# A change to a kernel

A Trainium2 kernel in raw Bass. Each change is traced through the code before it is run; then its result is given, and at the end why.

## The inputs

From the reference program:

~~~python
kernel_name = 'mk_adj_preln_d1_adj_r2_b7f4cd'
_drawn_inputs = setup_inputs
def setup_inputs(seed: int=0):
    np.random.seed(seed)
    _w = jnp.asarray
    def _rec_inputs():
        import jax
        import jax.numpy as jnp
        _gk = jax.random.key(seed)
        x = -0.0005207 + 1.001 * jax.random.normal(jax.random.fold_in(_gk, 1), (4096, 128), jnp.float32)
        _a = jax.random.bernoulli(jax.random.fold_in(_gk, 2), 0.00195312, (4096, 4096))
        _a = jnp.logical_or(_a, jnp.swapaxes(_a, -1, -2))
        _a = jnp.logical_or(_a, jnp.eye(4096, dtype=bool))
        _af = _a.astype(jnp.float32)
        adj = _af
        return (x, adj)
    x, adj = _rec_inputs()
    def _L0_gnn_setup():
        import jax, jax.numpy as jnp
        import numpy as np
        N = 4096
        EMB = 128
        EDGE_P = 0.004
        LN_EPS = 1e-05
        def _layernorm(h, g, b):
            mu = jnp.mean(h, axis=-1, keepdims=True)
            var = jnp.mean(jnp.square(h - mu), axis=-1, keepdims=True)
            return (h - mu) * jax.lax.rsqrt(var + LN_EPS) * g + b
        key = jax.random.key(seed)
        ks = jax.random.split(key, 10)
        x = jax.random.normal(ks[0], (N, EMB), dtype=jnp.float32)
        adj = (jax.random.uniform(ks[1], (N, N)) < EDGE_P).astype(jnp.float32)
        adj = jnp.fill_diagonal(adj, 1.0, inplace=False)
        s = 1.0 / np.sqrt(EMB)
        W1 = jax.random.normal(ks[2], (EMB, EMB), dtype=jnp.float32) * s
        b1 = jax.random.normal(ks[3], (EMB,), dtype=jnp.float32) * s
        W2 = jax.random.normal(ks[4], (EMB, EMB), dtype=jnp.float32) * s
        b2 = jax.random.normal(ks[5], (EMB,), dtype=jnp.float32) * s
        W3 = jax.random.normal(ks[6], (EMB, EMB), dtype=jnp.float32) * s
        b3 = jax.random.normal(ks[7], (EMB,), dtype=jnp.float32) * s
        ones = jnp.ones((EMB,), jnp.float32)
        zeros = jnp.zeros((EMB,), jnp.float32)
        return {'x': x, 'adj': adj, 'W1': W1, 'b1': b1, 'W2': W2, 'b2': b2, 'W3': W3, 'b3': b3, 'g1': ones, 'be1': zeros, 'g2': ones, 'be2': zeros, 'g3': ones, 'be3': zeros}
    _L0_gnn_all = _L0_gnn_setup()
    _L0_gnn_in = {k: v for k, v in _L0_gnn_all.items() if k in ('W1', 'b1', 'W2', 'b2', 'W3', 'b3', 'g1', 'be1', 'g2', 'be2', 'g3', 'be3')}
    del _L0_gnn_all
    return {'x': x, 'adj': adj, 'L0_gnn_W1': _L0_gnn_in['W1'], 'L0_gnn_b1': _L0_gnn_in['b1'], 'L0_gnn_W2': _L0_gnn_in['W2'], 'L0_gnn_b2': _L0_gnn_in['b2'], 'L0_gnn_W3': _L0_gnn_in['W3'], 'L0_gnn_b3': _L0_gnn_in['b3'], 'L0_gnn_g1': _L0_gnn_in['g1'], 'L0_gnn_be1': _L0_gnn_in['be1'], 'L0_gnn_g2': _L0_gnn_in['g2'], 'L0_gnn_be2': _L0_gnn_in['be2'], 'L0_gnn_g3': _L0_gnn_in['g3'], 'L0_gnn_be3': _L0_gnn_in['be3']}
def setup_inputs(seed=0):
    import zlib
    import numpy as np
    out = dict(_drawn_inputs(seed))
    spreads = {'L0_gnn_g1': (1.0, 0.2),
     'L0_gnn_be1': (0.0, 0.1),
     'L0_gnn_g2': (1.0, 0.2),
     'L0_gnn_be2': (0.0, 0.1),
     'L0_gnn_g3': (1.0, 0.2),
     'L0_gnn_be3': (0.0, 0.1)}
    factors = {}
    for name, (base, spread) in spreads.items():
        noise = np.random.default_rng([zlib.crc32(name.encode()), seed]).standard_normal(out[name].shape)
        drawn = base * np.exp(spread * noise) if base else spread * noise
        out[name] = jnp.asarray(drawn.astype(out[name].dtype))
    for name, factor in factors.items():
        out[name] = (out[name] * factor).astype(out[name].dtype)
    return out
~~~

## The kernel

This version passes the check below. Parts that the changes do not touch are left out, as marked.

~~~python
from contextlib import ExitStack
import concourse.bass as bass
from concourse import mybir
# ... lines 4 to 10 stand in the diff
AX = mybir.AxisListType
P = 128
N = 4096
E = 128
T = N // P
CW = 512
NC = N // CW
TC = CW // P
# ... lines 19 to 44 stand in the diff
LAST = 2 * NC
PACE, N_LAG, H_LAG = 12, 29, 33
WIDE = 4
FIRST_AT = [0] * NA + [(q - NA + 1) * T for q in range(NA, NC)]
FIRST_AT += [(NC - NA + max(WIDE, q - NC + 1)) * T for q in range(NC, LAST)]
FIRST_AT += [FIRST_AT[-1] + max(2, q - LAST + 1) * T for q in range(LAST, len(ITEMS))]
BACK_AT = []
# ... lines 52 to 56 left out
RUNS = [[0]]
for _q in range(1, LAST):
# ... lines 59 to 72 stand in the diff
    return i * len(STEPS[stage]) + (1 + T * sum(len(STEPS[s]) for s in range(stage)))
def after(stage, i, step):
    return tile_begins(stage, i) + (STEPS[stage].index(step) + 1)
def general_sync(nc, sp, m):
# ... lines 77 to 84 stand in the diff
                sp.wait_ge(m.step, after(stage, i, "result"))
                sp.dma_start(m.out[bass.ts(i, P), :], m.result[:, :]).then_inc(m.stored, 16)
    sp.wait_ge(m.stored, 16 * T)
def general_tensor(nc, pe, m):
# ... lines 89 to 95 stand in the diff
                last.then_inc(m.step, 1)
                pe.wait_ge(m.step, after(stage, i, "rowT_copied"))
# ... lines 98 to 107 left out
def general_scalar(nc, act, m):
    for stage in range(LAYERS + 1):
        with act.Fori(0, T) as i:
            if stage:
# ... lines 112 to 114 left out
                last.then_inc(m.step, 1)
            if stage < LAYERS:
                act.wait_ge(m.step, after(stage, i, "n_transposed"))
                nc.scalar.activation(m.nT[:, :], m.bank[1][:, 0:P], ACT.Copy).then_inc(m.step, 1)
# ... lines 119 to 124 stand in the diff
            nc.gpsimd.tensor_tensor(m.rstd[:, :], m.var[:, :], m.mhalf[:, 0:1], ALU.pow).then_inc(m.step, 1)
def general_vector(nc, dve, m):
    def carry():
        nc.vector.memset(m.carrier[:, :], 0.0)
    nc.vector.memset(m.eps[:, :], EPS).then_inc(m.step, 1)
    for stage in range(LAYERS + 1):
        with dve.Fori(0, T) as i:
            def then(ins, step):
                ins.then_inc(m.step, 1)
                dve.wait_ge(m.step, after(stage, i, step))
            if stage:
                dve.wait_ge(m.step, after(stage, i, "summed"))
                carry()
                then(nc.vector.tensor_copy(m.dinv_i[:, :], m.dinv[:, bass.ds(i, 1)]), "dinv_fetched")
                carry()
                then(nc.vector.tensor_copy(m.res_i[:, :], m.res[:, bass.ds(i, 1), :]), "residual_fetched")
                then(nc.vector.tensor_scalar(m.y[:, :], m.bank[0][:, 0:E], m.dinv_i[:, :], 0.0, ALU.mult, ALU.max),
                     "scaled")
# ... lines 143 to 151 stand in the diff
            then(nc.vector.bn_aggr(m.mv[:, :], m.st[:, :]), "moments")
            dve.wait_ge(m.step, after(stage, i, "rstd"))
# ... lines 154 to 171 left out
                then(nc.vector.tensor_tensor(m.result[:, :], m.n[:, :], m.xt[:, :], ALU.add), "result")
def build(nc, x, adj, w, b, g, be, out):
    x_v = x.rearrange("(t p) e -> p t e", p=P)
    out_v = out.rearrange("(t p) e -> p t e", p=P)
    adj_v = adj.rearrange("(t p) n -> t p n", p=P)
    ctx = ExitStack()
    with ctx:
        def sb(name, shape, dt):
            return ctx.enter_context(nc.sbuf_tensor(name, shape, dt))
# ... lines 181 to 200 stand in the diff
        dinv_out = sb("dinv_out", [P, T], FP32)
        mhalf = sb("mhalf", [P, TC], FP32)
        ones = sb("ones", [P, 1], FP32)
# ... lines 204 to 207 left out
        st = sb("st", [P, TC, 6], FP32)
        mv = sb("mv", [P, 2, TC, 2], FP32)
        vare = sb("vare", [P, 2, TC], FP32)
        rstd = sb("rstd", [P, 2, TC], FP32)
# ... lines 212 to 225 stand in the diff
            return ap.rearrange("p (t e) -> p t e", e=E)
        x_in = [sem(f"x_in{i}") for i in range(XPARTS)]
        params_in = sem("params_in")
        x_again = sem("x_again")
        slot_in = [sem(f"slot_in{i}") for i in range(SLOTS)]
        ident_0 = sem("ident_0")
        ident_ok = sem("ident_ok")
# ... lines 233 to 238 stand in the diff
        stat0 = sem("stat0")
# ... lines 240 to 253 stand in the diff
        y_ok = sem("y_ok")
# ... lines 255 to 262 left out
        nT_ok = sem("nT_ok")
        h_ps = sem("h_ps")
        h_ok = sem("h_ok")
        hi_ok = sem("hi_ok")
        lo_ok = sem("lo_ok")
        xb_ok = sem("xb_ok")
        ev_step = sem("ev_step")
        ev_ps = sem("ev_ps")
        clean_ok = sem("clean_ok")
        out_done = sem("out_done")
        class General:
# ... lines 274 to 290 stand in the diff
        m.row_in = sem("general_row_in")
        m.x_in = sem("general_x_in")
        m.stored = sem("general_stored")
        def unless_clean(eng):
            eng.wait_ge(clean_ok, 1)
            verdict = eng.alloc_register()
            eng.reg_load(verdict, clean[0:1, 0:1])
            return eng.If_eq(verdict, 0)
# ... lines 299 to 314 stand in the diff
                sp.dma_start(out_v[:, t0:t0 + nt, :], nres[:, t0:t0 + nt, :]).then_inc(out_done, 16)
            sp.wait_ge(out_done, 16 * (len(ITEMS) - LAST))
# ... lines 317 to 319 left out
        def _(pool):
            steps = [0]
            def chain(ins):
                steps[0] += 1
                ins.then_inc(pool_step, 1)
# ... lines 325 to 330 stand in the diff
                                    base=0, pattern=[[-1, P]], channel_multiplier=1).then_inc(ident_ok, 1)
            pool.wait_ge(ident_ok, 1)
            def rstd_of_x(i):
                pool.wait_ge(mv0_ok, i + 1)
                chain(nc.gpsimd.tensor_scalar(var0[:, :], mv0[:, :, 1], EPS, None, ALU.add))
                nc.gpsimd.tensor_tensor(rstd0[:, i * TC:(i + 1) * TC], var0[:, :], mhalf[:, :],
                                        ALU.pow).then_inc(rstd0_ok, 1)
            rstd_of_x(0)
# ... lines 339 to 345 stand in the diff
                                        ALU.mult).then_inc(dinv_ok, 1)
            nc.gpsimd.tensor_scalar(dinv_out[:, :], dinv[:, :], 1.0 / HS_SCALE, None, ALU.mult).then_inc(dout_ok, 1)
            def shift(q):
                l, _, t0, nt = ITEMS[q]
                pool.wait_ge(zg_ok, q + 1)
                nc.gpsimd.tensor_tensor(nres[:, t0:t0 + nt, :], tiles(yb[:, q % 2, :])[:, 0:nt, :],
                                        be_bc[:, l:l + 1, :].to_broadcast([P, nt, E]), ALU.add).then_inc(n_ok, 1)
# ... lines 353 to 358 stand in the diff
                pool.wait_ge(mv_ok, q + 1)
# ... lines 360 to 373 left out
        def _(act):
            tx = T // XPARTS
            for i in range(XPARTS):
                act.dma_start(x_sb[:, i * tx:(i + 1) * tx, :], x_v[:, i * tx:(i + 1) * tx, :]).then_inc(x_in[i], 16)
                if i == 0:
                    for l in range(LAYERS):
                        act.dma_start(w_sb[:, l, :], w[l]).then_inc(params_in, 16)
                        act.dma_start(b_bc[:, l, :], b[l].partition_broadcast(P)).then_inc(params_in, 16)
# ... lines 382 to 427 stand in the diff
            def standardise(q):
                act.wait_ge(rstd_ok, q + 1)
                y = tiles(yb[:, q % 2, :])
                for t in range(TC):
                    last = nc.scalar.activation(y[:, t, :], y[:, t, :], ACT.Identity, bias=nmr[:, q % 2, t:t + 1],
                                                scale=rstd[:, q % 2, t:t + 1])
# ... lines 434 to 448 stand in the diff
                ahead = 2 if run[0] == 0 else 1
                for q in run[:ahead]:
# ... lines 451 to 466 left out
                general_scalar(nc, act, m)
# ... lines 468 to 482 stand in the diff
                for t in range(TC):
                    last = nc.vector.bn_stats(st0[:, t, :], x_sb[:, i * TC + t, :])
# ... lines 485 to 492 left out
                for t in range(TC):
# ... lines 494 to 535 stand in the diff
                l, bk, t0, nt = ITEMS[q]
# ... lines 537 to 560 left out
            def gain(q):
                l, _, _, nt = ITEMS[q]
# ... lines 563 to 565 left out
            def result(q):
                _, _, t0, nt = ITEMS[q]
# ... lines 568 to 576 left out
                nc.vector.tensor_tensor(nres[:, t0:t0 + nt, :], y[:, 0:nt, :], xb[:, t0:t0 + nt, :],
                                        ALU.add).then_inc(n_ok, 1)
# ... lines 579 to 585 stand in the diff
                hs = hs_of[l + 1]
                dve.wait_ge(h_ok, q + 1)
                dve.wait_ge(hi_ok, q + 1)
# ... lines 589 to 600 stand in the diff
                    if q - 2 in run:
                        bias(q - 2)
                    if q - 1 in run:
# ... lines 604 to 668 stand in the diff
                for t in range(nt):
# ... lines 670 to 672 left out
            def transpose_n(q):
                _, bk, t0, nt = ITEMS[q]
# ... lines 675 to 678 left out
            def project(q):
# ... lines 680 to 710 stand in the diff
                accumulate(qs, k)
                for _ in qs:
                    g += 1
# ... lines 714 to 723 stand in the diff
                pe.wait_ge(lo_ok, e + 1)
# ... lines 725 to 727 left out
                if e < WIDE:
# ... lines 729 to 734 stand in the diff
                if k % TC == 0:
# ... lines 736 to 747 stand in the diff
# ... lines 748 to 769 left out
~~~

## The check

Each version is built for the chip and then run in the instruction-level simulator with its race detector on. The run must end, and the outputs must be finite and agree with the reference within bounds. A version can fail by a data race, a semaphore race, a deadlock, NaN or inf, wrong values, a read of memory that it has not written, or a refusal by the build. The simulator fills memory that was never written with NaN and refuses most reads of bytes that still belong to an earlier tile.

## Change 1, to the kernel above

~~~diff
--- before.py
+++ after.py
@@ -4,7 +4,6 @@
 FP32 = mybir.dt.float32
 FP16 = mybir.dt.float16
 FP8 = mybir.dt.float8e4
-FP8W = mybir.dt.float8e5
 I32 = mybir.dt.int32
 ALU = mybir.AluOpType
 ACT = mybir.ActivationFunctionType
@@ -19,26 +18,32 @@
 LAYERS = 3
 EPS = 1e-5
 HS_SCALE = 4096.0
+ACT_SHARE = ("act", "dve", "act", "dve", "act")
 UNIT = 2048
-UPB = N // UNIT
-UNITS = T * UPB
 SLOTS = 4
+UPPER = [(k, c, min(UNIT, N - c)) for k in range(T) for c in range(k * P, N, UNIT)]
+UPPER_OF = [[u for u, (kk, _, _) in enumerate(UPPER) if kk == k] for k in range(T)]
+LUNIT = 1024
+LSLOTS = 2
+LOWER = [(k, c, min(LUNIT, k * P - c)) for k in range(T) for c in range(0, k * P, LUNIT)]
+PARTS = 16
 NA = 6
-PRO_BANK, SYM_BANK = 6, 7
 XPARTS = 4
-DIGITS = 8
-GROUPS = []
-_used = DIGITS + 1
+USES, USES_OF = [("xT", 0, 0, "act"), ("h1", 0, 0, "dve")], []
+_mirrors = 0
 for _k in range(T):
-    _need = _k // TC + 1
-    if _used + _need > DIGITS:
-        GROUPS.append([])
-        _used = 0
-    GROUPS[-1].append((_k, _used))
-    _used += _need
-GROUP_ENDS = {g[-1][0]: n for n, g in enumerate(GROUPS)}
-GROUP_STARTS = {g[0][0]: n for n, g in enumerate(GROUPS)}
-FIRST_DIGIT = {k: d for g in GROUPS for k, d in g}
+    _first = len(USES)
+    for _j in range(0, _k, TC):
+        USES.append(("mirror", _j, min(TC, _k - _j), ACT_SHARE[_mirrors % len(ACT_SHARE)]))
+        _mirrors += 1
+    if _k // TC + 1 < NC:
+        if _k % TC == 1:
+            USES.insert(_first, ("xT", _k // TC + 1, 0, "act"))
+        if _k % TC == 2:
+            USES.insert(_first, ("h1", _k // TC + 1, 0, "dve"))
+    USES_OF.append(list(range(_first, len(USES))))
+def reads(engine, use):
+    return sum(u[3] == engine for u in USES[:use + 1])
 ITEMS = [(l, c, c * TC, TC) for l in range(LAYERS) for c in range(NC)]
 _l, _c, _t, _n = ITEMS.pop()
 ITEMS += [(_l, _c, _t, _n // 2), (_l, _c - 2, _t + _n // 2, _n // 2)]
@@ -59,14 +64,17 @@
     if BACK_AT[_q] > BACK_AT[_q - 1] + H_LAG:
         RUNS.append([])
     RUNS[-1].append(_q)
-EV_EXACT = 0
-EV_SYM = EV_EXACT + UNITS
-EV_LO = EV_SYM + len(GROUPS)
+EV_UPPER = 0
+EV_LOWER = EV_UPPER + len(UPPER)
+EV_DIAG = EV_LOWER + len(LOWER)
+EV_LO = EV_DIAG + NC
 EV_END = EV_LO + LAYERS * T
+VERIFY_STEP, VERIFY_RUN, VERIFY_LAST = 1, [18, 4, 4, 2], 7
+DIAG_AT = FIRST_AT[NC + WIDE] - T + 6
 _NORM = ["y", "stats", "moments", "variance", "rstd", "centred"]
 _NEXT = ["n_transposed", "nT_copied", "projected", "h", "h_kept", "h_scaled", "hs_stored"]
 _LAYER = ["row_transposed", "rowT_copied", "summed", "dinv_fetched", "residual_fetched", "scaled"]
-STEPS = ([["dinv_fetched"] + _NORM + ["n"] + _NEXT]
+STEPS = ([["row_summed", "dinv_found", "dinv_kept"] + _NORM + ["n"] + _NEXT]
          + [_LAYER + _NORM + ["gained", "n"] + _NEXT] * (LAYERS - 1)
          + [_LAYER + _NORM + ["gained", "n", "result"]])
 def tile_begins(stage, i):
@@ -77,8 +85,7 @@
     for stage in range(LAYERS + 1):
         with sp.Fori(0, T) as i:
             sp.wait_ge(m.step, tile_begins(stage, i))
-            if stage:
-                sp.dma_start(m.row[:, :], m.adj[bass.ts(i, P), :]).then_inc(m.row_in, 16)
+            sp.dma_start(m.row[:, :], m.adj[bass.ts(i, P), :]).then_inc(m.row_in, 16)
             if stage in (0, LAYERS):
                 sp.dma_start(m.xt[:, :], m.x[bass.ts(i, P), :]).then_inc(m.x_in, 16)
             if stage == LAYERS:
@@ -89,7 +96,7 @@
     for stage in range(LAYERS + 1):
         with pe.Fori(0, T) as i:
             if stage:
-                pe.wait_ge(m.row_in, (i + (stage - 1) * T + 1) * 16)
+                pe.wait_ge(m.row_in, (i + (stage * T + 1)) * 16)
                 for k in range(T):
                     last = nc.tensor.transpose(m.bank[k // TC][:, (k % TC) * P:(k % TC + 1) * P],
                                                m.row[:, k * P:(k + 1) * P], m.ident[:, :])
@@ -119,6 +126,9 @@
 def general_pool(nc, pool, m):
     for stage in range(LAYERS + 1):
         with pool.Fori(0, T) as i:
+            if stage == 0:
+                pool.wait_ge(m.step, after(stage, i, "row_summed"))
+                nc.gpsimd.tensor_tensor(m.dinv_i[:, :], m.rowsum_i[:, :], m.mhalf[:, 0:1], ALU.pow).then_inc(m.step, 1)
             pool.wait_ge(m.step, after(stage, i, "moments"))
             nc.gpsimd.tensor_tensor(m.var[:, :], m.mv[:, 1:2], m.eps[:, :], ALU.add).then_inc(m.step, 1)
             pool.wait_ge(m.step, after(stage, i, "variance"))
@@ -143,9 +153,12 @@
                 then(nc.vector.tensor_tensor(m.y[:, :], m.y[:, :], m.res_i[:, :], ALU.add), "y")
             else:
                 dve.wait_ge(m.x_in, (i + 1) * 16)
+                dve.wait_ge(m.row_in, (i + 1) * 16)
                 dve.wait_ge(m.step, tile_begins(stage, i))
+                then(nc.vector.tensor_reduce(m.rowsum_i[:, :], m.row[:, :], AX.X, ALU.add), "row_summed")
+                dve.wait_ge(m.step, after(stage, i, "dinv_found"))
                 carry()
-                then(nc.vector.tensor_copy(m.dinv_i[:, :], m.dinv[:, bass.ds(i, 1)]), "dinv_fetched")
+                then(nc.vector.tensor_copy(m.dinv[:, bass.ds(i, 1)], m.dinv_i[:, :]), "dinv_kept")
                 then(nc.vector.tensor_copy(m.y[:, :], m.xt[:, :]), "y")
             then(nc.vector.bn_stats(m.st[:, :], m.y[:, :]), "stats")
             carry()
@@ -181,20 +194,17 @@
         def sem(name):
             return ctx.enter_context(nc.semaphore(name))
         adj8 = sb("adj8", [P, T, N], FP8)
-        stage = sb("stage", [P, SLOTS * UNIT], FP32)
+        room = sb("room", [P, SLOTS * UNIT + UNIT // 2], FP32)
         nres = sb("nres", [P, T, E], FP32)
         hs_a = sb("hs_a", [P, T, 2, E], FP16)
         ident = sb("ident", [P, P], FP32)
-        wplus = sb("wplus", [P, DIGITS, P], FP8W)
-        wminus = sb("wminus", [P, DIGITS, P], FP8W)
-        zeros = sb("zeros", [P, P], FP8W)
+        ident8 = sb("ident8", [P, P], FP8)
         w_sb = sb("w_sb", [P, LAYERS, E], FP32)
         b_bc = sb("b_bc", [P, LAYERS, E], FP32)
         g_bc = sb("g_bc", [P, LAYERS, E], FP32)
         be_bc = sb("be_bc", [P, LAYERS, E], FP32)
-        junk = sb("junk", [P, 2, UNIT], FP8)
         evidence = sb("evidence", [P, EV_END], FP32)
-        rs_part = sb("rs_part", [P, T, UPB], FP32)
+        rs_part = sb("rs_part", [P, T, PARTS], FP32)
         rowsum = sb("rowsum", [P, T], FP32)
         dinv = sb("dinv", [P, T], FP32)
         dinv_in = sb("dinv_in", [P, T], FP32)
@@ -212,14 +222,24 @@
         nmean = sb("nmean", [P, 2, TC], FP32)
         nmr = sb("nmr", [P, 2, TC], FP32)
         ev_sum = sb("ev_sum", [P, 1], FP32)
+        tick = sb("tick", [P, 1], FP32)
         clean = sb("clean", [1, 1], I32)
         x_sb = adj8[:, T - 4:T, :].rearrange("p a n -> p (a n)").bitcast(FP32).rearrange("p (t e) -> p t e", e=E)
         xT = adj8[:, T - 5:T - 4, :].rearrange("p a n -> p (a n)").bitcast(FP32).rearrange("p (s n) -> p s n", n=CW)
-        hs_b = stage[:, 0:N].bitcast(FP16).rearrange("p (t h e) -> p t h e", h=2, e=E)
-        xb = stage[:, 0:N].rearrange("p (t e) -> p t e", e=E)
-        def epi(n):
-            return stage[:, N + 2 * n * CW:N + 2 * (n + 1) * CW].rearrange("p (s n) -> p s n", n=CW)
-        reluT, nT, yb, hb = epi(0), epi(1), epi(2), epi(3)
+        stage = room[:, 0:SLOTS * UNIT].rearrange("p (s n) -> p s n", n=UNIT)
+        junk = room[:, SLOTS * UNIT:].bitcast(FP8).rearrange("p (s n) -> p s n", n=UNIT)
+        hs_b = room[:, 0:N].bitcast(FP16).rearrange("p (t h e) -> p t h e", h=2, e=E)
+        xb = room[:, 0:N].rearrange("p (t e) -> p t e", e=E)
+        def tiles_of(t):
+            return t[:, :].rearrange("p (t e) -> p t e", e=E)
+        def slots(first, n, width):
+            return room[:, first:first + n * width].rearrange("p (s n) -> p s n", n=width)
+        reluT = slots(N, 2, CW)
+        yb = slots(N + 2 * CW, 2, CW)
+        nT = slots(N + 4 * CW, 1, CW)
+        hb = slots(N + 5 * CW, 1, CW)
+        lstage = slots(N + 6 * CW, LSLOTS, LUNIT)
+        diag_out = tiles_of(sb("diag_out", [P, CW], FP8))
         hs_of = [hs_a, hs_b, hs_a]
         bank = [ctx.enter_context(nc.psum_tensor(f"bank{i}", [P, CW], FP32)) for i in range(NC)]
         def tiles(ap):
@@ -233,6 +253,13 @@
         const_ok = sem("const_ok")
         converted = sem("converted")
         checked = sem("checked")
+        lslot_in = [sem(f"lslot_in{i}") for i in range(LSLOTS)]
+        verified = sem("verified")
+        spare_filled = sem("spare_filled")
+        read_by = {"act": sem("spare_read_act"), "dve": sem("spare_read_dve")}
+        parts_zero = sem("parts_zero")
+        diag_ps = sem("diag_ps")
+        diag_ok = sem("diag_ok")
         pool_step = sem("pool_step")
         dinv_ok = sem("dinv_ok")
         dout_ok = sem("dout_ok")
@@ -240,14 +267,10 @@
         mv0_ok = sem("mv0_ok")
         rstd0_ok = sem("rstd0_ok")
         relu0_ok = sem("relu0_ok")
-        xT_ps = sem("xT_ps")
         xT_ok = sem("xT_ok")
-        h1_ps = sem("h1_ps")
         h1_ok = sem("h1_ok")
         hi1_ok = sem("hi1_ok")
         lo1_ok = sem("lo1_ok")
-        sym_ps = sem("sym_ps")
-        sym_read = sem("sym_read")
         acc_done = sem("acc_done")
         relu_ok = sem("relu_ok")
         back_ps = sem("back_ps")
@@ -274,17 +297,17 @@
             pass
         m = General()
         taken = [0]
-        def room(cols):
+        def place(cols):
             first = taken[0]
             taken[0] += cols
             return adj8[:, :, :].rearrange("p t n -> p (t n)").bitcast(FP32)[:, first:taken[0]]
         m.x, m.adj, m.out = x, adj, out
-        m.row = room(N)
-        m.rowT = room(N).rearrange("p (t n) -> p t n", n=P)
-        m.hs = [room(N).rearrange("p (t n) -> p t n", n=E) for _ in range(2)]
-        m.xt, m.y, m.res_i, m.n, m.nT, m.h, m.result = (room(E) for _ in range(7))
-        m.dinv_i, m.var, m.rstd, m.eps, m.carrier = (room(1) for _ in range(5))
-        m.st, m.mv = room(6), room(2)
+        m.row = place(N)
+        m.rowT = place(N).rearrange("p (t n) -> p t n", n=P)
+        m.hs = [place(N).rearrange("p (t n) -> p t n", n=E) for _ in range(2)]
+        m.xt, m.y, m.res_i, m.n, m.nT, m.h, m.result = (place(E) for _ in range(7))
+        m.dinv_i, m.rowsum_i, m.var, m.rstd, m.eps, m.carrier = (place(1) for _ in range(6))
+        m.st, m.mv = place(6), place(2)
         m.res, m.dinv, m.ident, m.mhalf = nres, dinv, ident, mhalf
         m.w, m.b, m.g, m.be, m.bank, m.tiles = w_sb, b_bc, g_bc, be_bc, bank, tiles
         m.step = sem("general_step")
@@ -299,16 +322,20 @@
         block = ctx.enter_context(nc.Block())
         @block.sync
         def _(sp):
-            for u in range(UNITS):
-                s = u % SLOTS
+            for u, (k, c0, width) in enumerate(UPPER):
                 if u >= SLOTS:
                     sp.wait_ge(converted, u - SLOTS + 1)
                     sp.wait_ge(checked, u - SLOTS + 1)
-                c0 = (u % UPB) * UNIT
-                sp.dma_start(stage[:, s * UNIT:(s + 1) * UNIT],
-                             adj_v[u // UPB, :, c0:c0 + UNIT]).then_inc(slot_in[s], 16)
-            sp.wait_ge(acc_done, 2 * NC)
-            sp.dma_start(xb, x_v).then_inc(x_again, 16)
+                sp.dma_start(stage[:, u % SLOTS, 0:width],
+                             adj_v[k, :, c0:c0 + width]).then_inc(slot_in[u % SLOTS], 16)
+            for v, (k, c0, width) in enumerate(LOWER):
+                if v == 0:
+                    sp.wait_ge(converted, len(UPPER))
+                    sp.wait_ge(checked, len(UPPER))
+                if v >= LSLOTS:
+                    sp.wait_ge(verified, v - LSLOTS + 1)
+                sp.dma_start(lstage[:, v % LSLOTS, 0:width],
+                             adj_v[k, :, c0:c0 + width]).then_inc(lslot_in[v % LSLOTS], 16)
             for q in range(LAST, len(ITEMS)):
                 _, _, t0, nt = ITEMS[q]
                 sp.wait_ge(n_ok, q + 1)
@@ -325,6 +352,7 @@
                 pool.wait_ge(pool_step, steps[0])
             nc.gpsimd.memset(ident[:, :], 0.0).then_inc(ident_0, 1)
             nc.gpsimd.memset(mhalf[:, :], -0.5)
+            nc.gpsimd.memset(rs_part[:, :, :], 0.0).then_inc(parts_zero, 1)
             nc.gpsimd.memset(ones[:, :], 1.0)
             pool.wait_ge(ident_0, 1)
             nc.gpsimd.affine_select(out=ident[:, :], in_=ident[:, :], compare_op=ALU.not_equal, fill=1.0,
@@ -339,7 +367,15 @@
             for k in range(T):
                 if k % TC == 0 and k // TC + 1 < NC:
                     rstd_of_x(k // TC + 1)
-                pool.wait_ge(converted, UPB * (k + 1))
+                pool.wait_ge(converted, UPPER_OF[k][-1] + 1)
+                if k:
+                    for engine in ("act", "dve"):
+                        pool.wait_ge(read_by[engine], reads(engine, USES_OF[k][-1]))
+                width = PARTS // 2
+                while width > 1:
+                    chain(nc.gpsimd.tensor_tensor(rs_part[:, k, 0:width], rs_part[:, k, 0:width],
+                                                  rs_part[:, k, width:2 * width], ALU.add))
+                    width //= 2
                 chain(nc.gpsimd.tensor_tensor(rowsum[:, k:k + 1], rs_part[:, k, 0:1], rs_part[:, k, 1:2], ALU.add))
                 chain(nc.gpsimd.tensor_tensor(dinv[:, k:k + 1], rowsum[:, k:k + 1], mhalf[:, 0:1], ALU.pow))
                 nc.gpsimd.tensor_scalar(dinv_in[:, k:k + 1], dinv[:, k:k + 1], HS_SCALE, None,
@@ -353,6 +389,8 @@
             for q in range(len(ITEMS)):
                 l, _, _, nt = ITEMS[q]
                 if q == LAST:
+                    pool.wait_ge(acc_done, LAST)
+                    pool.dma_start(xb, x_v).then_inc(x_again, 16)
                     pool.wait_ge(x_again, 16)
                     nc.gpsimd.tensor_tensor(xb, xb, be_bc[:, LAYERS - 1:LAYERS, :].to_broadcast([P, T, E]),
                                             ALU.add).then_inc(xb_ok, 1)
@@ -382,46 +420,52 @@
                         act.dma_start(g_bc[:, l, :], g[l].partition_broadcast(P)).then_inc(params_in, 16)
                         act.dma_start(be_bc[:, l, :], be[l].partition_broadcast(P)).then_inc(params_in, 16)
             def convert(u):
-                s, k, c0 = u % SLOTS, u // UPB, (u % UPB) * UNIT
-                act.wait_ge(slot_in[s], 16 * (u // SLOTS + 1))
-                if k == T - 5:
-                    act.wait_ge(h1_ps, NC)
-                if k == T - 4:
-                    act.wait_ge(xT_ps, NC)
-                nc.scalar.activation(adj8[:, k, c0:c0 + UNIT], stage[:, s * UNIT:(s + 1) * UNIT], ACT.Copy,
-                                     accum_out=rs_part[:, k, u % UPB:u % UPB + 1],
+                k, c0, width = UPPER[u]
+                act.wait_ge(slot_in[u % SLOTS], 16 * (u // SLOTS + 1))
+                nc.scalar.activation(adj8[:, k, c0:c0 + width], stage[:, u % SLOTS, 0:width], ACT.Copy,
+                                     accum_out=rs_part[:, k, u - UPPER_OF[k][0]:u - UPPER_OF[k][0] + 1],
                                      saturate=False).then_inc(converted, 1)
-            def copy_xT(i):
-                act.wait_ge(xT_ps, i + 1)
-                if i >= 2:
-                    act.wait_ge(h1_ps, i - 1)
-                nc.scalar.activation(xT[:, i % 2, :], bank[PRO_BANK][:, :], ACT.Copy).then_inc(xT_ok, 1)
+            def read_spare(use, k):
+                kind, i, n, engine = USES[use]
+                if engine != "act":
+                    return
+                act.wait_ge(spare_filled, use + 1)
+                src = bank[NA + use % 2]
+                if kind == "xT":
+                    if i >= 2:
+                        act.wait_ge(h1_ok, i - 1)
+                    nc.scalar.activation(xT[:, i % 2, :], src[:, :], ACT.Copy).then_inc(read_by["act"], 1)
+                else:
+                    nc.scalar.activation(adj8[:, k, i * P:(i + n) * P], src[:, 0:n * P], ACT.Copy,
+                                         accum_out=rs_part[:, k, 2 + i // TC:3 + i // TC],
+                                         saturate=False).then_inc(read_by["act"], 1)
             def high_1(k):
                 act.wait_ge(dinv_ok, k + 1)
                 act.wait_ge(h1_ok, k // TC + 1)
                 nc.scalar.activation(hs_a[:, k, 0, :], nres[:, k, :], ACT.Copy,
                                      scale=dinv_in[:, k:k + 1]).then_inc(hi1_ok, 1)
-            def read_sym(n):
-                act.wait_ge(sym_ps, n + 1)
-                nc.scalar.activation(bank[SYM_BANK][:, :], bank[SYM_BANK][:, :], ACT.Abs,
-                                     accum_out=evidence[:, EV_SYM + n:EV_SYM + n + 1]).then_inc(sym_read, 1)
-            copy_xT(0)
+            act.wait_ge(parts_zero, 1)
+            read_spare(0, 0)
             for k in range(T):
-                convert(UPB * k)
+                if k == T - 5:
+                    act.wait_ge(h1_ok, NC)
+                uses, units = USES_OF[k], UPPER_OF[k]
+                half = (len(uses) + 1) // 2
+                convert(units[0])
+                for use in uses[:half]:
+                    read_spare(use, k)
                 if k:
                     high_1(k - 1)
-                convert(UPB * k + 1)
-                if k % TC == 1 and k // TC + 1 < NC:
-                    copy_xT(k // TC + 1)
-                if k and k - 1 in GROUP_ENDS:
-                    read_sym(GROUP_ENDS[k - 1])
+                for u in units[1:]:
+                    convert(u)
+                for use in uses[half:]:
+                    read_spare(use, k)
             high_1(T - 1)
-            read_sym(len(GROUPS) - 1)
             def relu_out(q):
                 _, bk, _, nt = ITEMS[q]
                 act.wait_ge(acc_done, q + 1)
                 if q == 0:
-                    act.wait_ge(checked, UNITS)
+                    act.wait_ge(checked, len(UPPER))
                 if q >= 2:
                     act.wait_ge(back_ps, q - 1)
                 nc.scalar.activation(reluT[:, q % 2, 0:nt * P], bank[bk][:, 0:nt * P], ACT.Relu).then_inc(relu_ok, 1)
@@ -434,15 +478,15 @@
                 last.then_inc(z_ok, 1)
             def copy_nT(q):
                 act.wait_ge(nT_ps, q + 1)
-                if q >= 2:
-                    act.wait_ge(h_ps, q - 1)
-                nc.scalar.activation(nT[:, q % 2, :], bank[ITEMS[q][1]][:, :], ACT.Copy).then_inc(nT_ok, 1)
+                if q:
+                    act.wait_ge(h_ps, q)
+                nc.scalar.activation(nT[:, 0, :], bank[ITEMS[q][1]][:, :], ACT.Copy).then_inc(nT_ok, 1)
             def high(q):
                 l, _, t0, nt = ITEMS[q]
                 act.wait_ge(h_ok, q + 1)
                 for t in range(nt):
                     k = t0 + t
-                    last = nc.scalar.activation(hs_of[l + 1][:, k, 0, :], tiles(hb[:, q % 2, :])[:, t, :], ACT.Copy,
+                    last = nc.scalar.activation(hs_of[l + 1][:, k, 0, :], tiles(hb[:, 0, :])[:, t, :], ACT.Copy,
                                                 scale=dinv_in[:, k:k + 1])
                 last.then_inc(hi_ok, 1)
             for run in RUNS:
@@ -468,15 +512,36 @@
         @block.vector
         def _(dve):
             def check(u):
-                s = u % SLOTS
-                dve.wait_ge(slot_in[s], 16 * (u // SLOTS + 1))
+                _, _, width = UPPER[u]
+                dve.wait_ge(slot_in[u % SLOTS], 16 * (u // SLOTS + 1))
                 if u >= 2:
                     dve.wait_ge(checked, u - 1)
-                src = stage[:, s * UNIT:(s + 1) * UNIT]
-                nc.vector.scalar_tensor_tensor(out=junk[:, u % 2, :], in0=src, scalar=1.0, in1=src,
+                src = stage[:, u % SLOTS, 0:width]
+                nc.vector.scalar_tensor_tensor(out=junk[:, u % 2, 0:width], in0=src, scalar=1.0, in1=src,
                                                op0=ALU.is_equal, op1=ALU.not_equal,
-                                               accum_out=evidence[:, EV_EXACT + u:EV_EXACT + u + 1],
+                                               accum_out=evidence[:, EV_UPPER + u:EV_UPPER + u + 1],
                                                saturate=False).then_inc(checked, 1)
+            verifies = [0]
+            def verify(n):
+                for v in range(verifies[0], min(verifies[0] + n, len(LOWER))):
+                    k, c0, width = LOWER[v]
+                    dve.wait_ge(lslot_in[v % LSLOTS], 16 * (v // LSLOTS + 1))
+                    src = lstage[:, v % LSLOTS, 0:width]
+                    nc.vector.scalar_tensor_tensor(out=src, in0=src, scalar=1.0, in1=adj8[:, k, c0:c0 + width],
+                                                   op0=ALU.mult, op1=ALU.not_equal,
+                                                   accum_out=evidence[:, EV_LOWER + v:EV_LOWER + v + 1]
+                                                   ).then_inc(verified, 1)
+                verifies[0] = min(verifies[0] + n, len(LOWER))
+            def verify_diagonal(d):
+                dve.wait_ge(diag_ps, d + 1)
+                if d:
+                    dve.wait_ge(diag_ok, d)
+                first = d * TC * (T + 1)
+                own = adj8[:, :, :].rearrange("p t (s n) -> p (t s) n", n=P)[:, first:first + (TC - 1) * (T + 1) + 1:T + 1, :]
+                nc.vector.scalar_tensor_tensor(out=diag_out, in0=tiles(bank[NC - 2 + d % 2][:, :]), scalar=1.0, in1=own,
+                                               op0=ALU.mult, op1=ALU.not_equal,
+                                               accum_out=evidence[:, EV_DIAG + d:EV_DIAG + d + 1],
+                                               saturate=False).then_inc(diag_ok, 1)
             def norm_x(i):
                 if i % (NC // XPARTS) == 0:
                     dve.wait_ge(x_in[i // (NC // XPARTS)], 16)
@@ -494,42 +559,55 @@
                     xt = x_sb[:, i * TC + t, :]
                     last = nc.vector.tensor_scalar(xt, xt, mv0[:, t, 0:1], 0.0, ALU.subtract, ALU.max)
                 last.then_inc(relu0_ok, 1)
-            def h_1(i):
-                dve.wait_ge(h1_ps, i + 1)
+            def h_1(i, src):
                 dve.wait_ge(rstd0_ok, i + 1)
                 for t in range(TC):
                     k = i * TC + t
-                    last = nc.vector.scalar_tensor_tensor(out=nres[:, k, :], in0=tiles(bank[PRO_BANK][:, :])[:, t, :],
+                    last = nc.vector.scalar_tensor_tensor(out=nres[:, k, :], in0=tiles(src)[:, t, :],
                                                           scalar=rstd0[:, k:k + 1], in1=b_bc[:, 0, :],
                                                           op0=ALU.mult, op1=ALU.add)
                 last.then_inc(h1_ok, 1)
+            def read_spare(use, k):
+                kind, i, n, engine = USES[use]
+                if engine != "dve":
+                    return
+                dve.wait_ge(spare_filled, use + 1)
+                src = bank[NA + use % 2]
+                if kind == "h1":
+                    h_1(i, src[:, :])
+                    dve.wait_ge(h1_ok, i + 1)
+                    nc.vector.memset(tick[:, :], 0.0).then_inc(read_by["dve"], 1)
+                else:
+                    nc.vector.tensor_scalar(adj8[:, k, i * P:(i + n) * P], src[:, 0:n * P], 0.0, 0.0, ALU.add, ALU.add,
+                                            accum_out=rs_part[:, k, 2 + i // TC:3 + i // TC],
+                                            saturate=False).then_inc(read_by["dve"], 1)
             def low_1(k):
                 dve.wait_ge(hi1_ok, k + 1)
                 nc.vector.scalar_tensor_tensor(out=hs_a[:, k, 1, :], in0=nres[:, k, :], scalar=dinv_in[:, k:k + 1],
                                                in1=hs_a[:, k, 0, :], op0=ALU.mult, op1=ALU.subtract,
                                                accum_out=evidence[:, EV_LO + k:EV_LO + k + 1]).then_inc(lo1_ok, 1)
             dve.wait_ge(ident_ok, 1)
-            nc.vector.memset(zeros[:, :], 0.0)
-            for d in range(DIGITS):
-                nc.vector.tensor_scalar(wplus[:, d, :], ident[:, :], float(4 ** d), None, ALU.mult, saturate=False)
-                last = nc.vector.tensor_scalar(wminus[:, d, :], ident[:, :], -float(4 ** d), None, ALU.mult,
-                                               saturate=False)
-            last.then_inc(const_ok, 1)
-            check(0)
-            check(1)
+            nc.vector.tensor_copy(ident8[:, :], ident[:, :], saturate=False).then_inc(const_ok, 1)
+            dve.wait_ge(parts_zero, 1)
             norm_x(0)
+            dve.wait_ge(params_in, 16 * 4 * LAYERS)
+            read_spare(1, 0)
             for k in range(T):
+                if k == T - 5:
+                    dve.wait_ge(read_by["act"], reads("act", USES_OF[k][0] - 1))
+                uses, units = USES_OF[k], UPPER_OF[k]
+                half = (len(uses) + 1) // 2
+                check(units[0])
+                for use in uses[:half]:
+                    read_spare(use, k)
                 if k:
-                    check(UPB * k)
                     low_1(k - 1)
-                    check(UPB * k + 1)
-                else:
-                    dve.wait_ge(params_in, 16 * 4 * LAYERS)
-                    h_1(0)
+                for u in units[1:]:
+                    check(u)
+                for use in uses[half:]:
+                    read_spare(use, k)
                 if k % TC == 0 and k // TC + 1 < NC:
                     norm_x(k // TC + 1)
-                if k % TC == 2 and k // TC + 1 < NC:
-                    h_1(k // TC + 1)
             low_1(T - 1)
             dve.wait_ge(dout_ok, 1)
             def residual(q):
@@ -579,7 +657,9 @@
             def bias(q):
                 l, bk, _, nt = ITEMS[q]
                 dve.wait_ge(h_ps, q + 1)
-                nc.vector.tensor_tensor(tiles(hb[:, q % 2, :]), tiles(bank[bk][:, :]),
+                if q:
+                    dve.wait_ge(lo_ok, q)
+                nc.vector.tensor_tensor(tiles(hb[:, 0, :]), tiles(bank[bk][:, :]),
                                         b_bc[:, l + 1:l + 2, :].to_broadcast([P, nt, E]), ALU.add).then_inc(h_ok, 1)
             def low(q):
                 l, _, t0, nt = ITEMS[q]
@@ -589,12 +669,12 @@
                 for t in range(nt):
                     k = t0 + t
                     ev = EV_LO + (l + 1) * T + k
-                    last = nc.vector.scalar_tensor_tensor(out=hs[:, k, 1, :], in0=tiles(hb[:, q % 2, :])[:, t, :],
+                    last = nc.vector.scalar_tensor_tensor(out=hs[:, k, 1, :], in0=tiles(hb[:, 0, :])[:, t, :],
                                                           scalar=dinv_in[:, k:k + 1], in1=hs[:, k, 0, :],
                                                           op0=ALU.mult, op1=ALU.subtract,
                                                           accum_out=evidence[:, ev:ev + 1])
                 last.then_inc(lo_ok, 1)
-            for run in RUNS:
+            for n, run in enumerate(RUNS):
                 for q in range(run[0], run[-1] + 3):
                     if q in run:
                         residual(q)
@@ -604,65 +684,75 @@
                         gain(q - 1)
                     if q - 2 in run:
                         low(q - 2)
-            dve.wait_ge(lo_ok, LAST)
-            dve.wait_ge(sym_read, len(GROUPS))
-            nc.vector.tensor_scalar(evidence[:, EV_LO:EV_END], evidence[:, EV_LO:EV_END], 0.0, None,
-                                    ALU.mult).then_inc(ev_step, 1)
-            dve.wait_ge(ev_step, 1)
-            nc.vector.tensor_reduce(ev_sum[:, :], evidence[:, :], AX.X, ALU.add).then_inc(ev_step, 1)
+                    verify(VERIFY_STEP)
+                verify(VERIFY_RUN[n])
+                if n == 0:
+                    for d in range(NC):
+                        verify_diagonal(d)
             for q in range(LAST, len(ITEMS)):
                 residual(q)
                 result(q)
-                if q == LAST + 2:
+                verify(VERIFY_LAST)
+                if q == len(ITEMS) - 4:
+                    verify(len(LOWER))
+                    dve.wait_ge(verified, len(LOWER))
+                    dve.wait_ge(lo_ok, LAST)
+                    dve.wait_ge(diag_ok, NC)
+                    nc.vector.tensor_scalar(evidence[:, EV_LO:EV_END], evidence[:, EV_LO:EV_END], 0.0, None,
+                                            ALU.mult).then_inc(ev_step, 1)
+                    dve.wait_ge(ev_step, 1)
+                    nc.vector.tensor_reduce(ev_sum[:, :], evidence[:, :], AX.X, ALU.add).then_inc(ev_step, 1)
+                if q == len(ITEMS) - 3:
                     dve.wait_ge(ev_ps, 1)
-                    nc.vector.tensor_scalar(clean[:, :], bank[NC - 1][0:1, 0:1], 0.0, None,
-                                            ALU.is_equal).then_inc(clean_ok, 1)
+                    nc.vector.tensor_scalar(clean[:, :], bank[0][0:1, 0:1], 0.0, None, ALU.is_equal).then_inc(clean_ok, 1)
             with unless_clean(dve):
                 dve.wait_ge(out_done, 16 * (len(ITEMS) - LAST))
                 general_vector(nc, dve, m)
         @block.tensor
         def _(pe):
-            def transpose_x(i):
-                pe.wait_ge(relu0_ok, i + 1)
-                if i:
-                    pe.wait_ge(h1_ok, i)
-                for t in range(TC):
-                    last = nc.tensor.transpose(bank[PRO_BANK][:, t * P:(t + 1) * P], x_sb[:, i * TC + t, :], ident[:, :])
-                last.then_inc(xT_ps, 1)
-            def project_x(i):
-                pe.wait_ge(xT_ok, i + 1)
-                for t in range(TC):
-                    last = nc.tensor.matmul(bank[PRO_BANK][:, t * E:(t + 1) * E], xT[:, i % 2, t * P:(t + 1) * P],
-                                            w_sb[:, 0, :], start=True, stop=True)
-                last.then_inc(h1_ps, 1)
-            def symmetry(k):
-                pe.wait_ge(converted, UPB * (k + 1))
-                if k in GROUP_STARTS:
-                    if GROUP_STARTS[k]:
-                        pe.wait_ge(sym_read, GROUP_STARTS[k])
-                    nc.tensor.matmul(bank[SYM_BANK][:, :], zeros[:, :], adj8[:, 0, 0:CW],
-                                     start=True, stop=False)
-                for j0 in range(0, k + 1, TC):
-                    d = FIRST_DIGIT[k] + j0 // TC
-                    j1 = min(j0 + TC, k + 1)
-                    for j in range(j0, j1):
-                        nc.tensor.matmul(bank[SYM_BANK][:, (j - j0) * P:(j - j0 + 1) * P],
-                                         adj8[:, j, k * P:(k + 1) * P], wplus[:, d, :], start=False, stop=False)
-                    last = nc.tensor.matmul(bank[SYM_BANK][:, 0:(j1 - j0) * P], wminus[:, d, :],
-                                            adj8[:, k, j0 * P:j1 * P], start=False,
-                                            stop=(k in GROUP_ENDS and j1 == k + 1))
-                if k in GROUP_ENDS:
-                    last.then_inc(sym_ps, 1)
+            def fill_spare(use, k):
+                kind, i, n, _ = USES[use]
+                if use >= 2:
+                    engine = USES[use - 2][3]
+                    pe.wait_ge(read_by[engine], reads(engine, use - 2))
+                dst = bank[NA + use % 2]
+                if kind == "xT":
+                    pe.wait_ge(relu0_ok, i + 1)
+                    for t in range(TC):
+                        last = nc.tensor.transpose(dst[:, t * P:(t + 1) * P], x_sb[:, i * TC + t, :], ident[:, :])
+                elif kind == "h1":
+                    xT_use = USES.index(("xT", i, 0, "act"))
+                    pe.wait_ge(read_by["act"], reads("act", xT_use))
+                    for t in range(TC):
+                        last = nc.tensor.matmul(dst[:, t * E:(t + 1) * E], xT[:, i % 2, t * P:(t + 1) * P],
+                                                w_sb[:, 0, :], start=True, stop=True)
+                else:
+                    pe.wait_ge(converted, UPPER_OF[i + n - 1][-1] + 1)
+                    for t in range(n):
+                        last = nc.tensor.matmul(dst[:, t * P:(t + 1) * P], adj8[:, i + t, k * P:(k + 1) * P],
+                                                ident8[:, :], start=True, stop=True)
+                last.then_inc(spare_filled, 1)
+            def product(q, k, part):
+                l, bk, t0, nt = ITEMS[q]
+                last = nc.tensor.matmul(bank[bk][:, 0:nt * P], hs_of[l][:, k, part, :],
+                                        adj8[:, k, t0 * P:(t0 + nt) * P],
+                                        start=(k == 0 and part == 0), stop=(k == T - 1 and part == 1))
+                if k == T - 1 and part == 1:
+                    last.then_inc(acc_done, 1)
             def accumulate(qs, k):
-                hs = hs_of[ITEMS[qs[0]][0]]
                 for part in range(2):
                     for q in qs:
-                        _, bk, t0, nt = ITEMS[q]
-                        last = nc.tensor.matmul(bank[bk][:, 0:nt * P], hs[:, k, part, :],
-                                                adj8[:, k, t0 * P:(t0 + nt) * P],
-                                                start=(k == 0 and part == 0), stop=(k == T - 1 and part == 1))
-                        if k == T - 1 and part == 1:
-                            last.then_inc(acc_done, 1)
+                        product(q, k, part)
+            def diagonal(d):
+                if d == 0:
+                    pe.wait_ge(lo_ok, NC)
+                if d >= 2:
+                    pe.wait_ge(diag_ok, d - 1)
+                for t in range(TC):
+                    k = d * TC + t
+                    last = nc.tensor.matmul(bank[NC - 2 + d % 2][:, t * P:(t + 1) * P], adj8[:, k, k * P:(k + 1) * P],
+                                            ident8[:, :], start=True, stop=True)
+                last.then_inc(diag_ps, 1)
             def back(q):
                 _, bk, _, nt = ITEMS[q]
                 pe.wait_ge(relu_ok, q + 1)
@@ -680,31 +770,38 @@
                 l, bk, _, nt = ITEMS[q]
                 pe.wait_ge(nT_ok, q + 1)
                 for t in range(nt):
-                    last = nc.tensor.matmul(bank[bk][:, t * E:(t + 1) * E], nT[:, q % 2, t * P:(t + 1) * P],
+                    last = nc.tensor.matmul(bank[bk][:, t * E:(t + 1) * E], nT[:, 0, t * P:(t + 1) * P],
                                             w_sb[:, l + 1, :], start=True, stop=True)
                 last.then_inc(h_ps, 1)
             pe.wait_ge(ident_ok, 1)
-            transpose_x(0)
+            fill_spare(0, 0)
             pe.wait_ge(params_in, 16 * 4 * LAYERS)
-            project_x(0)
+            fill_spare(1, 0)
             pe.wait_ge(const_ok, 1)
-            for k in range(T):
-                if k:
-                    pe.wait_ge(lo1_ok, k)
-                    accumulate(range(NA), k - 1)
-                if k % TC == 1 and k // TC + 1 < NC:
-                    transpose_x(k // TC + 1)
-                symmetry(k)
-                if k % TC == 1 and k // TC + 1 < NC:
-                    project_x(k // TC + 1)
-            pe.wait_ge(lo1_ok, T)
-            accumulate(range(NA), T - 1)
+            for k in range(T + 2):
+                uses = USES_OF[k] if k < T else []
+                if k < 2:
+                    for use in uses:
+                        fill_spare(use, k)
+                    continue
+                pe.wait_ge(lo1_ok, k - 1)
+                slots_at = [n * 2 * NA // max(1, len(uses)) for n in range(len(uses))]
+                n_mm = 0
+                for part in range(2):
+                    for q in range(NA):
+                        for use, at in zip(uses, slots_at):
+                            if at == n_mm:
+                                fill_spare(use, k)
+                        product(q, k - 2, part)
+                        n_mm += 1
             due = {}
             for q in range(len(ITEMS) - 1):
                 due.setdefault(BACK_AT[q], []).append((back, q))
                 if q < LAST:
                     due.setdefault(BACK_AT[q] + N_LAG, []).append((transpose_n, q))
                     due.setdefault(BACK_AT[q] + H_LAG, []).append((project, q))
+            for d in range(NC):
+                due.setdefault(DIAG_AT + 3 * d, []).append((diagonal, d))
             g = 0
             def products(qs, k):
                 nonlocal g
@@ -714,10 +811,9 @@
                     for step, q in due.pop(g, ()):
                         step(q)
             for q in range(NA, NC):
-                if q == PRO_BANK:
-                    pe.wait_ge(h1_ok, NC)
-                if q == SYM_BANK:
-                    pe.wait_ge(sym_read, len(GROUPS))
+                if q == NA:
+                    for engine in ("act", "dve"):
+                        pe.wait_ge(read_by[engine], reads(engine, len(USES)))
                 for k in range(T):
                     products([q], k)
             for e in range(NC):
@@ -729,6 +825,8 @@
                     for k in range((e + 1) * TC):
                         products([NC + e], k)
             for q in range(NC + WIDE, LAST):
+                if ITEMS[q][1] == NC - 2:
+                    pe.wait_ge(diag_ok, NC)
                 for k in range(T):
                     products([q], k)
             for k in range(T):
@@ -736,12 +834,10 @@
                     pe.wait_ge(lo_ok, NC + k // TC + 1)
                 products([LAST, LAST + 1], k)
             for q in range(LAST + 2, len(ITEMS)):
-                if q == LAST + 3:
+                if q == len(ITEMS) - 2:
                     pe.wait_ge(ev_step, 2)
-                    nc.tensor.matmul(bank[NC - 1][0:1, 0:1], ev_sum[:, :], ones[:, :], start=True,
+                    nc.tensor.matmul(bank[0][0:1, 0:1], ev_sum[:, :], ones[:, :], start=True,
                                      stop=True).then_inc(ev_ps, 1)
-                if ITEMS[q][1] == NC - 1:
-                    pe.wait_ge(clean_ok, 1)
                 if q == len(ITEMS) - 1:
                     pe.wait_ge(y_ok, q - 2)
                 for k in range(T):
~~~

### Trace

1. Hunks in order.
- Constants: `FP8W` goes; `UPPER`, `LOWER`, `USES`, `USES_OF`, `reads` arrive; `EV_*`, `DIAG_AT` and `STEPS[0]` change.
- General path: adjacency row DMA at stage 0, row sum and dinv recomputed, `row_in` threshold shifted.
- Memory: `room` replaces `stage` and `junk`; `ident8`, `diag_out`, `tick`, wider `rs_part`; `nT` and `hb` drop to one slot; `lstage` added.
- Semaphores: `lslot_in`, `verified`, `spare_filled`, `read_by`, `parts_zero`, `diag_ps`, `diag_ok`; the symmetry ones go.
- Sync: upper loads, then lower loads. Pool: zeroing, tree sum, the `xb` DMA.
- Scalar, Vector: `read_spare`, `verify`, `verify_diagonal`, late evidence. Tensor: `fill_spare` on banks 6 and 7, products two tiles behind, `diagonal`, verdict in bank 0.

2. Tables. `UPPER` has two units for k=0..15 and one for k=16..31: 48. `LOWER` has 8+16+24+28 = 76. `EV_END` = 48+76+8+96 = 228. For k=1 the uses are 2 = xT 1 (act) and 3 = mirror (0,1) (act); for k=2 they are 4 = h1 1 (dve) and 5 = mirror (0,2) (dve). k=31 has eight mirrors.

3. Space. Named large items: `adj8` 131072, `room` 36864, `nres` 16384, `hs_a` 16384, `ident` 512, `ident8` 128, parameters 6144, `evidence` 912, `rs_part` 2048, four [P,T] tensors 512, `diag_out` 512: 211472. Printed small ones (`mhalf` 16, `ones` 4, `st` 96, `mv` 64, `vare`, `rstd`, `nmean`, `nmr` 128, `ev_sum`, `tick`, `clean` 12) add 320, giving 211792. `st0`, `mv0`, `var0`, `rstd0` should add 96+32+16+128 = 272, about 212064. The Trainium skill's SBUF page leaves about 208 KiB, 212992. Growth against the old code is 128+1792+512+200+4−2176 = 460 bytes. Declarations on left-out lines keep this from being exact, but it fits by the forms seen.

4. Overlays in `room`. `hs_b` and `xb` take 0..4096, `reluT` ..5120, `yb` ..6144, `nT` ..6656, `hb` ..7168, `lstage` 7168..9216, which is exactly the end. `lstage` lies over stage slot 3 and `junk`. Can a lower DMA overwrite them early? `sp.wait_ge(converted, len(UPPER))` and the same for `checked` come first. The other overlays follow `act.wait_ge(checked, len(UPPER))` before relu 0. Closed.

5. Upper loading. Unit 4 refills slot 0 after `converted` 1 and `checked` 1; the last unit 47 waits for 44. Each slot has its own DMA semaphore and never two DMAs in flight on it, so the Trainium skill's DMA warning about shared semaphores is respected. Lower unit v waits `verified` v−1, the user of the same slot.

6. Mirrors. `adj8[:, i + t, k * P:(k + 1) * P]` as stationary operand against `ident8` gives the transposed block, stored at row k, column block i+t. Are its bytes converted? `converted, UPPER_OF[i + n - 1][-1] + 1` covers all rows up to i+n−1. `ident8` is ordered by `const_ok`. Each matmul writes its own 128 columns with start; clearing bits does not alter earlier columns, as the PSUM page states.

7. Banks 6 and 7 alternate by use. Use 2 waits read_by act 1 (use 0), use 3 waits read_by dve 1 (use 1), use 31 or any later one waits for its use−2. Is an h1 read complete when counted? `dve.wait_ge(h1_ok, i + 1)` precedes the `tick` memset carrying the increment. The next `tick` write, use 4, follows `spare_filled` 5, and PE filled use 3 only after the first tick. Ordered.

8. Row sums. Columns 0,1 hold units and 2..9 mirrors; others are zero by `parts_zero`. The tree uses widths 8, 4, 2, then adds columns 0 and 1: all sixteen counted. Pool waits for both readers through the last use of k.

9. Pipeline deadlock? At k, PE needs `lo1_ok` k−1, produced by low_1(k−2) in Vector iteration k−1, after high_1(k−2) in Scalar iteration k−1. First-half uses are read before high_1 and low_1 on both engines, so PE's use−2 waits are met; the first two second-half fills need nothing from high_1(k−1), and later ones wait for reads queued behind it, while it needs only work through row k−1. xT i is filled at k=4(i−1)+1, after norm_x(i) at 4(i−1). `slots_at` for eight uses is 0,1,3,4,6,7,9,10, all below 12. No cycle.

10. xT and x_sb live in rows 27..31. h1 7 is at k=26. Scalar waits `h1_ok, NC` at k=27; Vector waits read_by act through row 26. All transposes and projections precede h1 7. Products of row k−2 follow its `dinv_ok`, hence every mirror and unit of that row.

11. Single slots. copy_nT(q) waits `h_ps` q, and project(q−1) is due before transpose_n(q) given a pace of 12 against lags 29 and 33. bias(q) waits `lo_ok` q; low waits `hi_ok`, so both readers of `hb` are finished.

12. Verification. Is a row-31 Scalar mirror visible to Vector's verify? It comes after residual(0), which depends on products of k=31, hence on `dinv_ok` 32 and `read_by`. Diagonal block index is k*33: first = 132d, step 33, correct. `diag_out` reuse waits `diag_ok` d.

13. Diagonal timing. `FIRST_AT[12]` = 224, so diagonals fall at g=198,201,...,219, during item 12 in bank 4. `lo_ok` 8 frees banks 6,7, and item 14 waits `diag_ok` 8. Could it deadlock? Vector stops in verify_diagonal before residual(8). transpose_n(8) is due no earlier than 192+29 = 221, after 219. back(9) and back(10) near 204 and 216 need relu_out(9), relu_out(10); relu_out(10) may follow standardise(8), which needs Vector. The lines fixing `BACK_AT` and Scalar's loop order are left out. A few steps of lag in `BACK_AT` puts back(10) beyond 219. This stays open, without a printed cycle.

14. `VERIFY_RUN[n]` needs at most four runs; `BACK_AT` is left out, and the gaps shown by `FIRST_AT` do not call for more.

15. End. `LAST` is 16 and there are 25 items. Vector verifies all 76 units by q=21, then reduces. PE waits `ev_step` 2 at q=23, g=544, after back(21) due near 512. Bank 0 belonged to item 16, already read. Item 24 in bank 5 still waits `y_ok` 22. Pool's `xb` DMA waits `acc_done` 16, so `hs_b` is no longer read.

16. General path. Stage 0 has three steps in place of `dinv_fetched`, with matching increments: Vector, Pool, Vector. PE waits `(i + stage*T + 1)*16`, matching the additional T row DMAs. `place` totals well under 32768 words. The symmetric 0/1 adjacency skips the path at run time.

17. Weighing. No printed line leaves an access unordered or a value wrong. The riskiest new accesses are the mirror writes over `xT`, closed by `dve.wait_ge(read_by["act"], reads("act", USES_OF[k][0] - 1))` and `act.wait_ge(h1_ok, NC)`. The remaining risk is the diagonal schedule of step 13, a possible hang. The forecast is a pass.

Verdict before the run: it passes the check (chance of passing: 76 in 100).

### Result

The version deadlocked.

~~~text
DeadlockException: Deadlock detected!
simulate(): machine quiescent with 44 timeline(s) still parked — deadlock:
  core 0 I-1025: parked on SemWait { wait: SyncWait { sync_type: semaphore, id: 140, ant_name: Some("mv_ok"), wait_mode: sem_ge_imm, wait_value: Some(9), wait_reg: None }, receive_overhead_ns: 8 }
  core 0 I-1762: parked on SemWait { wait: SyncWait { sync_type: semaphore, id: 141, ant_name: Some("rstd_ok"), wait_mode: sem_ge_imm, wait_value: Some(9), wait_reg: None }, receive_overhead_ns: 8 }
  core 0 I-249: parked on SemWait { wait: SyncWait { sync_type: semaphore, id: 117, ant_name: Some("verified"), wait_mode: sem_ge_imm, wait_value: Some(29), wait_reg: None }, receive_overhead_ns: 0 }
  core 0 I-2818: parked on SemWait { wait: SyncWait { sync_type: semaphore, id: 122, ant_name: Some("diag_ps"), wait_mode: sem_ge_imm, wait_value: Some(8), wait_reg: None }, receive_overhead_ns: 11 }
  core 0 I-5632: parked on SemWait { wait: SyncWait { sync_type: semaphore, id: 136, ant_name: Some("relu_ok"), wait_mode: sem_ge_imm, wait_value: Some(11), wait_reg: None }, receive_overhead_ns: 29 }
[cut]
~~~

## Trying a fix

Step 13's open cycle closed. Vector holds at `diag_ps` 8, Tensor at `relu_ok` 11, Scalar at `rstd_ok` 9, Pool at `mv_ok` 9; the list is cut. `diagonal(6)`, g=216, ran; `diagonal(7)`, g=219, did not. The repair is to place every diagonal before back(10); a spacing of two does.

~~~diff
--- before.py
+++ after.py
@@ -802,5 +802,5 @@
                     due.setdefault(BACK_AT[q] + H_LAG, []).append((project, q))
             for d in range(NC):
-                due.setdefault(DIAG_AT + 3 * d, []).append((diagonal, d))
+                due.setdefault(DIAG_AT + 2 * d, []).append((diagonal, d))
             g = 0
             def products(qs, k):
~~~

The diagonals now fall at g=198 to 212. Seven signals were reached with the last of them at 216, so back(10) comes after 212 and Vector can finish before it blocks Tensor. Each diagonal still waits for `lo_ok` 8 or for its bank's `diag_ok`, so no access loses its order and no space is added. What remains is a second fault hidden behind item 8, in the late verification or the verdict; their printed waits form no cycle. Chance of passing: 83 in 100.

The patched version passed the check.

The run confirms that a spacing of two ends the hang without a failure behind it; the patched version was not run on a chip. It cures the fault: all eight diagonals now precede back(10). It gives up the wider spacing only. The margin still rests on the left-out `BACK_AT`.

The forecast's "Each diagonal still waits" is false: `diagonal(1)` waits for neither count, only following `diagonal(0)`, which waits for `lo_ok`, in queue order.

## Why change 1 failed

Engines that wait for each other must agree on an order: no step queued ahead of a check's input may depend on work that the checking engine does after that check. Before the change the symmetry sums were read by Scalar during the conversion of the rows and just after it, and Vector waited for `sym_read` only after its last run. A chip would hang too: the Trainium skill's page on hangs lists unsatisfiable semaphore waits as a cause.

The trace in hindsight. Step 13 named the right place and nearly the whole cycle, then left it with "This stays open, without a printed cycle", and step 17 forecast a pass.

It offered the case in which `back(10)` falls beyond 219 and did not follow the near case to its end. Its own estimate, near 216, comes before `diagonal(7)` at 219. The fixed loop `for d in range(NC)` placed before item 8, beside diagonals interleaved with later `back` steps, showed that risk before the run.

Step 3 also miscounts. The old digits give 22 groups, so `evidence` grows by 46 words, 184 bytes and not 200, and the net growth is 444 bytes, not 460. The conclusion on space is unaffected.

To carry over. When a batch of checks is moved ahead of a later item on one engine, list every step that the producing engine issues before the last check's input. Confirm that none of them waits, through any chain, on work that the checking engine does after the checks.
